# Step table moved from DRAM into SBUF at half the group capacity, with two edge-gate buffers folded into the accumulator's spare columns

A Trainium2 kernel in raw Bass, reviewed for correctness before it was run.

## The reference

~~~python
import numpy as np
import jax
import jax.numpy as jnp
def _softmax(x, axis=-1):
    return jax.nn.softmax(x, axis=axis)
def _gelu(x):
    return jax.nn.gelu(x, approximate=True)
def _silu(x):
    return jax.nn.silu(x)
def _sigmoid(x):
    return jax.nn.sigmoid(x)
def _layernorm(x, axis=-1, eps=1e-05):
    m = jnp.mean(x, axis=axis, keepdims=True)
    v = jnp.var(x, axis=axis, keepdims=True)
    return (x - m) / jnp.sqrt(v + eps)
def _scatter_add(tgt, idx, src, axis=0):
    return tgt.at[idx].add(src)
def _segment_sum(src, seg, n):
    return jax.ops.segment_sum(src, seg, n)
kernel_name = 'mk_gnn_resnorm_d4_gnn_r8_777f32'
def setup_inputs(seed: int=0):
    np.random.seed(seed)
    _w = jnp.asarray
    def _rec_inputs():
        import jax
        import jax.numpy as jnp
        _gk = jax.random.key(seed)
        x = -0.000202 + 1 * jax.random.normal(jax.random.fold_in(_gk, 1), (6250, 128), jnp.float32)
        _s = jax.random.randint(jax.random.fold_in(_gk, 2), (50000,), 0, 6250, jnp.int32)
        _d = jax.random.randint(jax.random.fold_in(_gk, 3), (50000,), 0, 6250, jnp.int32)
        _loop = jnp.arange(6250, dtype=jnp.int32)
        src = jnp.concatenate([_s, _d, _loop])
        dst = jnp.concatenate([_d, _s, _loop])
        _o = jnp.argsort(dst, stable=True)
        src = src[_o]
        dst = dst[_o]
        edge_attr_128 = -5.16925e-05 + 1.00005 * jax.random.normal(jax.random.fold_in(_gk, 12), (106250, 128), jnp.float32)
        node_vec = -0.00396605 + 0.997609 * jax.random.normal(jax.random.fold_in(_gk, 14), (6250,), jnp.float32)
        return (x, src, dst, edge_attr_128, node_vec)
    x, src, dst, edge_attr_128, node_vec = _rec_inputs()
    def _L0_gnn_setup():
        import jax, jax.numpy as jnp
        import numpy as np
        N_NODES = 6250
        N_EDGES = 100000
        IN_CH = 128
        OUT_CH = 128
        key = jax.random.key(seed)
        k1, k2, k3, k4 = jax.random.split(key, 4)
        x = jax.random.normal(k1, (N_NODES, IN_CH), dtype=jnp.float32)
        edge_index = jax.random.randint(k2, (2, N_EDGES), 0, N_NODES, dtype=jnp.int64)
        W = jax.random.normal(k3, (OUT_CH, IN_CH), dtype=jnp.float32) / np.sqrt(IN_CH)
        b = jax.random.normal(k4, (OUT_CH,), dtype=jnp.float32) * 0.01
        agg_weight = jnp.ones((1,), dtype=jnp.float32)
        return {'x': x, 'edge_index': edge_index, 'W': W, 'b': b, 'agg_weight': agg_weight}
    _L0_gnn_all = _L0_gnn_setup()
    _L0_gnn_in = {k: v for k, v in _L0_gnn_all.items() if k in ('W', 'b', 'agg_weight')}
    del _L0_gnn_all
    def _L1_gnn_setup():
        import jax, jax.numpy as jnp
        import numpy as np
        N = 12500
        E = 200000
        D = 128
        NEG_SLOPE = 0.2
        def _edge_softmax(logits, dst, n):
            m = jax.ops.segment_max(logits, dst, num_segments=n)
            ex = jnp.exp(logits - m[dst])
            denom = jax.ops.segment_sum(ex, dst, num_segments=n)
            return ex / denom[dst]
        key = jax.random.key(seed)
        ks = jax.random.split(key, 8)
        s = 1.0 / np.sqrt(D)
        return {'feat': jax.random.normal(ks[0], (N, D), dtype=jnp.float32), 'simi_weight': jax.random.normal(ks[1], (N,), dtype=jnp.float32), 'W_homo': jax.random.normal(ks[2], (D, D), dtype=jnp.float32) * s, 'b_homo': jnp.zeros((D,), dtype=jnp.float32), 'W_hete': jax.random.normal(ks[3], (D, D), dtype=jnp.float32) * s, 'b_hete': jnp.zeros((D,), dtype=jnp.float32), 'W_self': jax.random.normal(ks[4], (D, D), dtype=jnp.float32) * s, 'b_self': jnp.zeros((D,), dtype=jnp.float32), 'src_idx': jax.random.randint(ks[5], (E,), 0, N, dtype=jnp.int32), 'dst_idx': jax.random.randint(ks[6], (E,), 0, N, dtype=jnp.int32)}
    _L1_gnn_all = _L1_gnn_setup()
    _L1_gnn_in = {k: v for k, v in _L1_gnn_all.items() if k in ('W_homo', 'b_homo', 'W_hete', 'b_hete', 'W_self', 'b_self')}
    del _L1_gnn_all
    def _L2_gnn_setup():
        import jax, jax.numpy as jnp
        import numpy as np
        N = 12500
        E = 125000
        D = 128
        OUT = 128
        key = jax.random.key(seed)
        k1, k2, k3, k4, k5 = jax.random.split(key, 5)
        feats = jax.random.normal(k1, (N, D), dtype=jnp.float32)
        src = jax.random.randint(k2, (E,), 0, N, dtype=jnp.int32)
        dst = jax.random.randint(k3, (E,), 0, N, dtype=jnp.int32)
        W = jax.random.normal(k4, (OUT, 3 * D), dtype=jnp.float32) * np.float32(1.0 / np.sqrt(3 * D))
        b = jax.random.normal(k5, (OUT,), dtype=jnp.float32) * np.float32(0.01)
        return {'feats': feats, 'W': W, 'b': b, 'src': src, 'dst': dst}
    _L2_gnn_all = _L2_gnn_setup()
    _L2_gnn_in = {k: v for k, v in _L2_gnn_all.items() if k in ('W', 'b')}
    del _L2_gnn_all
    def _L3_gnn_setup():
        import jax, jax.numpy as jnp
        import numpy as np
        N_NODES = 6250
        N_EDGES = 100000
        C = 128
        D = 128
        Z = 2 * C + D
        key = jax.random.key(seed)
        ks = jax.random.split(key, 7)
        x = jax.random.normal(ks[0], (N_NODES, C), dtype=jnp.float32)
        edge_index = jax.random.randint(ks[1], (2, N_EDGES), 0, N_NODES, dtype=jnp.int64)
        edge_attr = jax.random.normal(ks[2], (N_EDGES, D), dtype=jnp.float32)
        s = 1.0 / np.sqrt(Z)
        W_f = jax.random.uniform(ks[3], (Z, C), dtype=jnp.float32, minval=-s, maxval=s)
        b_f = jax.random.uniform(ks[4], (C,), dtype=jnp.float32, minval=-s, maxval=s)
        W_s = jax.random.uniform(ks[5], (Z, C), dtype=jnp.float32, minval=-s, maxval=s)
        b_s = jax.random.uniform(ks[6], (C,), dtype=jnp.float32, minval=-s, maxval=s)
        return {'x': x, 'edge_index': edge_index, 'edge_attr': edge_attr, 'W_f': W_f, 'b_f': b_f, 'W_s': W_s, 'b_s': b_s}
    _L3_gnn_all = _L3_gnn_setup()
    _L3_gnn_in = {k: v for k, v in _L3_gnn_all.items() if k in ('W_f', 'b_f', 'W_s', 'b_s')}
    del _L3_gnn_all
    return {'x': x, 'src': src, 'dst': dst, 'edge_attr_128': edge_attr_128, 'node_vec': node_vec, 'L0_gnn_W': _L0_gnn_in['W'], 'L0_gnn_b': _L0_gnn_in['b'], 'L0_gnn_agg_weight': _L0_gnn_in['agg_weight'], 'L1_gnn_W_homo': _L1_gnn_in['W_homo'], 'L1_gnn_b_homo': _L1_gnn_in['b_homo'], 'L1_gnn_W_hete': _L1_gnn_in['W_hete'], 'L1_gnn_b_hete': _L1_gnn_in['b_hete'], 'L1_gnn_W_self': _L1_gnn_in['W_self'], 'L1_gnn_b_self': _L1_gnn_in['b_self'], 'L2_gnn_W': _L2_gnn_in['W'], 'L2_gnn_b': _L2_gnn_in['b'], 'L3_gnn_W_f': _L3_gnn_in['W_f'], 'L3_gnn_b_f': _L3_gnn_in['b_f'], 'L3_gnn_W_s': _L3_gnn_in['W_s'], 'L3_gnn_b_s': _L3_gnn_in['b_s']}
def reference(x, src, dst, edge_attr_128, node_vec, L0_gnn_W, L0_gnn_b, L0_gnn_agg_weight, L1_gnn_W_homo, L1_gnn_b_homo, L1_gnn_W_hete, L1_gnn_b_hete, L1_gnn_W_self, L1_gnn_b_self, L2_gnn_W, L2_gnn_b, L3_gnn_W_f, L3_gnn_b_f, L3_gnn_W_s, L3_gnn_b_s):
    import jax
    import jax.numpy as jnp
    def _L0_gnn_ref(x, edge_index, W, b, agg_weight):
        import jax, jax.numpy as jnp
        import numpy as np
        N_NODES = 6250
        N_EDGES = 100000
        IN_CH = 128
        OUT_CH = 128
        row, col = (edge_index[0], edge_index[1])
        messages = jnp.einsum('ei,oi->eo', x[col], W) + b
        out = jax.ops.segment_sum(messages * agg_weight, row, num_segments=x.shape[0])
        return out
    def _L1_gnn_ref(feat, simi_weight, W_homo, b_homo, W_hete, b_hete, W_self, b_self, src_idx, dst_idx):
        import jax, jax.numpy as jnp
        import numpy as np
        N = 12500
        E = 200000
        D = 128
        NEG_SLOPE = 0.2
        def _edge_softmax(logits, dst, n):
            m = jax.ops.segment_max(logits, dst, num_segments=n)
            ex = jnp.exp(logits - m[dst])
            denom = jax.ops.segment_sum(ex, dst, num_segments=n)
            return ex / denom[dst]
        n = feat.shape[0]
        e = simi_weight[src_idx]
        lrelu = lambda x: jnp.where(x > 0, x, NEG_SLOPE * x)
        a_homo = _edge_softmax(lrelu(e), dst_idx, n)
        a_hete = _edge_softmax(lrelu(-e), dst_idx, n)
        mask = e > 0
        w_homo = jnp.where(mask, a_homo, 0.0)
        w_hete = jnp.where(mask, 0.0, a_hete)
        fsrc = feat[src_idx]
        neigh_homo = jax.ops.segment_sum(fsrc * w_homo[:, None], dst_idx, num_segments=n)
        neigh_hete = jax.ops.segment_sum(fsrc * w_hete[:, None], dst_idx, num_segments=n)
        h_neigh = neigh_homo @ W_homo + b_homo + (neigh_hete @ W_hete + b_hete)
        return feat @ W_self + b_self + h_neigh
    def _L2_gnn_ref(feats, W, b, src, dst):
        import jax, jax.numpy as jnp
        import numpy as np
        N = 12500
        E = 125000
        D = 128
        OUT = 128
        n = feats.shape[0]
        msg_sum = jax.ops.segment_sum(feats[src], dst, num_segments=n)
        deg = jax.ops.segment_sum(jnp.ones(src.shape, feats.dtype), dst, num_segments=n)
        h = msg_sum / jnp.maximum(deg, 1.0)[:, None]
        concat_ftrs = jnp.concatenate([feats, h, feats], axis=1)
        ftrs = jnp.tanh(concat_ftrs @ W.T + b)
        ftrs = ftrs / jnp.linalg.norm(ftrs)
        return ftrs
    def _L3_gnn_ref(x, edge_index, edge_attr, W_f, b_f, W_s, b_s):
        import jax, jax.numpy as jnp
        import numpy as np
        N_NODES = 6250
        N_EDGES = 100000
        C = 128
        D = 128
        Z = 2 * C + D
        src = edge_index[0]
        dst = edge_index[1]
        z = jnp.concatenate([x[dst], x[src], edge_attr], axis=-1)
        gate = jax.nn.sigmoid(z @ W_f + b_f)
        core = jax.nn.softplus(z @ W_s + b_s)
        msg = gate * core
        agg = jax.ops.segment_sum(msg, dst, num_segments=x.shape[0])
        return x + agg
    edge_index = jnp.stack([src, dst])
    x = _layernorm(x + _L0_gnn_ref(x, edge_index, L0_gnn_W, L0_gnn_b, L0_gnn_agg_weight), axis=-1)
    x = _layernorm(x + _L1_gnn_ref(x, node_vec, L1_gnn_W_homo, L1_gnn_b_homo, L1_gnn_W_hete, L1_gnn_b_hete, L1_gnn_W_self, L1_gnn_b_self, src, dst), axis=-1)
    x = _layernorm(x + _L2_gnn_ref(x, L2_gnn_W, L2_gnn_b, src, dst), axis=-1)
    x = _layernorm(x + _L3_gnn_ref(x, edge_index, edge_attr_128, L3_gnn_W_f, L3_gnn_b_f, L3_gnn_W_s, L3_gnn_b_s), axis=-1)
    return x
_drawn_inputs = setup_inputs
def setup_inputs(seed=0):
    import zlib
    import numpy as np
    out = dict(_drawn_inputs(seed))
    spreads = {'L1_gnn_b_homo': (0.0, 0.1), 'L1_gnn_b_hete': (0.0, 0.1), 'L1_gnn_b_self': (0.0, 0.1)}
    factors = {}
    for name, (base, spread) in spreads.items():
        noise = np.random.default_rng([zlib.crc32(name.encode()), seed]).standard_normal(out[name].shape)
        drawn = base * np.exp(spread * noise) if base else spread * noise
        out[name] = jnp.asarray(drawn.astype(out[name].dtype))
    for name, factor in factors.items():
        out[name] = (out[name] * factor).astype(out[name].dtype)
    return out
~~~

## The kernel before

This version passed the check below.

Parts that the change does not touch are left out, as marked.

~~~python
import concourse.bass as bass
from concourse import mybir
from contextlib import ExitStack
F32 = mybir.dt.float32
BF16 = mybir.dt.bfloat16
I32 = mybir.dt.int32
ALU = mybir.AluOpType
ACT = mybir.ActivationFunctionType
AX = mybir.AxisListType
REDUCE_MAX = bass.bass_isa.ReduceOp.max
REDUCE_ADD = bass.bass_isa.ReduceOp.add
P = 128
D = 128
NODES = 6250
EDGES = 106250
WINDOWS = 50
NODES_PAD = WINDOWS * P
NOWHERE = NODES_PAD
TILES = -(-EDGES // P)
EMPTY_TILE = TILES
TILES_PAD = TILES + 1
TILE_ROWS = -(-TILES // P)
HALF = 4
STEPS = 2 * HALF
GROUPS_PER_PARTITION = 2
GROUPS_MAX = P * GROUPS_PER_PARTITION
assert (GROUPS_MAX - 2) * STEPS >= 2 * (TILES + WINDOWS)
ROW_PARTS = 4
STEP_COLUMNS = (GROUPS_PER_PARTITION + 1) * STEPS
TABLES = 4
SCATTER_ROWS = NODES_PAD + P
TILE_CODE = 64
FAR = 1000.0
EPS = 1e-5
SLOPE = 0.2
SOFT_RANGE = 60.0
LOWEST = -3.0e38
EXP_LN_SET = 6
class Memory:
    def __init__(self, nc, ctx):
        def sb(name, shape, dtype=F32):
            return ctx.enter_context(nc.sbuf_tensor(name, shape, dtype))
        self.nc = nc
        self.turn = ctx.enter_context(nc.semaphore("turn"))
        self.projection = sems(nc, ctx, *("project_" + s for s in (
            "transposed", "copied", "summed", "sums_free", "prepared", "first_staged", "others_staged",
            "staged_free")))
# ... lines 48 to 50 left out
        self.v = sb("v", [P, WINDOWS])
        self.acc = sb("acc", [P, WINDOWS, 2 * D + 2])
        self.nodes = sb("nodes", [P, 51, 2 * D + 2])
        self.src_i = sb("src_i", [P, TILES_PAD], I32)
        self.src_f = sb("src_f", [P, TILES_PAD])
        self.dst_f = sb("dst_f", [P, TILES_PAD])
        self.window_base = sb("window_base", [P, WINDOWS])
        self.column = sb("column", [P, P])
        self.lane = sb("lane", [P, 1])
        self.ident = sb("ident", [P, P])
        self.shift = sb("shift", [P, WINDOWS, 2])
        self.v_top = sb("v_top", [P, 2])
        self.groups = sb("groups", [P, 1], I32)
        self.passes = sb("passes", [P, 4], I32)
        self.agg = sb("agg", [P, 1])
        self.xt = sb("xt", [P, 2, 3, P])
        self.w0 = sb("w0", [P, D])
        self.w1 = sb("w1", [P, 3, D])
        self.w2 = sb("w2", [P, 3, D])
        self.w3 = sb("w3", [P, 3, 2 * D])
        self.b0 = sb("b0", [P, D])
        self.b1 = sb("b1", [P, 3, D])
        self.b2 = sb("b2", [P, D])
        self.b3 = sb("b3", [P, 2 * D])
        self.steps = nc.dram_tensor("steps", [GROUPS_MAX, ROW_PARTS * STEPS], I32).ap()
        self.partial = [nc.dram_tensor(f"partial{i}", [SCATTER_ROWS, D], F32).ap() for i in range(TABLES)]
        self.x_rows = nc.dram_tensor("x_rows", [NODES_PAD, D + 2], F32).ap()
        self.weighted_rows = nc.dram_tensor("weighted_rows", [NODES_PAD, 2 * D + 2], F32).ap()
        self.b_rows = nc.dram_tensor("b_rows", [NODES_PAD, 2 * D], F32).ap()
def sems(nc, ctx, *names):
    return [ctx.enter_context(nc.semaphore(n)) for n in names]
def by_window(rows):
    return rows.rearrange("(w p) d -> p w d", p=P)
def step_registers(eng, mem, name, group, windows=False, tiles=False, before=False):
    limits = [WINDOWS - 1] * STEPS + [TILES_PAD - 1] * STEPS + [WINDOWS - 1] * STEPS
    asked = [k for k, on in enumerate((windows, tiles, before)) if on]
    first, end = asked[0] * STEPS, (asked[-1] + 1) * STEPS
    regs = [eng.alloc_register(f"{name}{u}") for u in range(first, end)]
    if not isinstance(group, int):
        group = mem.nc.s_assert_within(group, 0, GROUPS_MAX - 1, skip_runtime_bounds_check_because=(
            "a group is at most the one after the last, and group_count() is GROUPS_MAX - 2 at most"))
    eng.load(regs, mem.steps[bass.ds(group, 1), first:end])
    values = [eng.snap(r, donate=True, min_val=0, max_val=limits[u]) for u, r in zip(range(first, end), regs)]
    return [values[k * STEPS - first:(k + 1) * STEPS - first] for k in range(asked[0], asked[-1] + 1)]
def group_count(eng, mem):
    return eng.value_load(mem.groups[0:1, 0:1], min_val=1, max_val=GROUPS_MAX - 2)
def all_groups(eng, mem):
    return group_count(eng, mem), 0
def groups_if_wide(eng, mem):
    return [eng.value_load(mem.passes[0:1, k:k + 1], min_val=0, max_val=GROUPS_MAX - 2) for k in range(2)]
def groups_unless_wide(eng, mem):
    return [eng.value_load(mem.passes[0:1, k:k + 1], min_val=k == 2, max_val=GROUPS_MAX - 2) for k in range(2, 4)]
def window(ap, w):
    return ap[:, bass.ds(w, 1), :].rearrange("p a b -> p (a b)")
def phase_setup(nc, mem, a):
    with ExitStack() as ctx:
        def sb(name, shape, dtype=F32):
            return ctx.enter_context(nc.sbuf_tensor(name, shape, dtype))
        dst_i = sb("dst_i", [P, TILES_PAD], I32)
        lane_i = sb("lane_i", [P, 1], I32)
        column_i = sb("column_i", [P, P], I32)
        base_i = sb("base_i", [P, WINDOWS], I32)
        tile_i = sb("tile_i", [P, TILE_ROWS], I32)
        step_i = sb("step_i", [P, STEP_COLUMNS], I32)
        tile_dst = sb("tile_dst", [P, TILE_ROWS, P], I32)
        v_in = sb("v_in", [P, WINDOWS])
        tile_no = sb("tile_no", [P, TILE_ROWS])
# ... lines 118 to 122 left out
        over_all = sb("over_all", [P, 2 * WINDOWS + 2])
        count = sb("count", [P, WINDOWS])
        ended = sb("ended", [P, WINDOWS])
        jump = sb("jump", [P, WINDOWS])
        ones = sb("ones", [P, WINDOWS])
        step_f = sb("step_f", [P, STEP_COLUMNS])
        code = sb("code", [P, STEP_COLUMNS])
        part = sb("part", [P, STEP_COLUMNS])
        code_i = sb("code_i", [P, STEP_COLUMNS], I32)
        decoded = sb("decoded", [P, GROUPS_PER_PARTITION, ROW_PARTS, STEPS], I32)
        small = sb("small", [P, 4])
        (indices_in, tiles_in, nodes_in, const_made, link, edges_ready, all_reduced,
         zeros_made, steps_made, stored) = sems(
            nc, ctx, "indices_in", "tiles_in", "nodes_in", "const_made", "setup_link", "edges_ready",
            "all_reduced", "zeros_made", "steps_made", "setup_stored")
        with nc.Block() as block:
            @block.sync
            def _(sp):
                sp.dma_start(tile_dst[:], a["dst_tiles"]).then_inc(tiles_in, 16)
                sp.dma_start(v_in[:], a["node_vec_cols"]).then_inc(tiles_in, 16)
                sp.dma_start(mem.src_i[:], a["src_cols"]).then_inc(indices_in, 16)
                sp.dma_start(dst_i[:], a["dst_cols"]).then_inc(indices_in, 16)
                sp.dma_start(mem.x, by_window(a["x"])).then_inc(nodes_in, 16)
                sp.dma_start(mem.agg[:], a["L0_gnn_agg_weight"].broadcast_to([P, 1])).then_inc(nodes_in, 16)
# ... lines 147 to 150 left out
                    sp.dma_start(mem.b1[:, j, :], a["L1_b_" + name].broadcast_to([P, D])).then_inc(nodes_in, 16)
                for dst, name in ((mem.b0, "L0_b"), (mem.b2, "L2_b"), (mem.b3, "L3_b")):
                    sp.dma_start(dst[:], a[name].broadcast_to(list(dst.shape))).then_inc(nodes_in, 16)
                sp.wait_ge(zeros_made, 1)
                for table in mem.partial:
                    sp.dma_start(table.rearrange("(p r) d -> p (r d)", p=P),
                                 mem.nodes[:].rearrange("p w d -> p (w d)")[:, 0:SCATTER_ROWS // P * D]
                                 ).then_inc(stored, 16)
                sp.wait_ge(steps_made, 1)
                sp.dma_start(mem.steps.rearrange("(p g) s -> p (g s)", p=P),
                             decoded[:].rearrange("p g k s -> p (g k s)")).then_inc(stored, 16)
                sp.wait_ge(nodes_in, 16 * 14)
                sp.wait_ge(stored, 16 * (TABLES + 1))
            @block.gpsimd
            def _(pool):
                pool.iota(lane_i[:], [[0, 1]], base=0, channel_multiplier=1)
                pool.iota(column_i[:], [[1, P]], base=0, channel_multiplier=0)
                pool.iota(base_i[:], [[P, WINDOWS]], base=0, channel_multiplier=0)
                pool.iota(tile_i[:], [[P, TILE_ROWS]], base=0, channel_multiplier=1)
                pool.iota(step_i[:], [[1, STEP_COLUMNS]], base=-STEPS,
                          channel_multiplier=GROUPS_PER_PARTITION * STEPS).then_inc(const_made, 1)
                pool.memset(mem.nodes[:], 0.0).then_inc(zeros_made, 1)
                pool.wait_ge(edges_ready, 1)
                pool.partition_all_reduce(over_all[:], first_last[:], P, REDUCE_MAX).then_inc(all_reduced, 1)
            @block.vector
            def _(dve):
# ... lines 177 to 213 left out
                nc.vector.tensor_copy(mem.dst_f[:], dst_i[:])
                dve.wait_ge(all_reduced, 1)
                last1, far_first = over_all[:, 0:WINDOWS], over_all[:, WINDOWS:2 * WINDOWS]
                v_top = over_all[:, 2 * WINDOWS:2 * WINDOWS + 2]
# ... lines 218 to 233 left out
                                                    ALU.is_ge, ALU.mult))
                    link_op(nc.vector.tensor_tensor(code[:], code[:], part[:], ALU.add))
                total = ended[:, WINDOWS - 1:WINDOWS]
                link_op(nc.vector.scalar_tensor_tensor(code[:], step_f[:], total, code[:], ALU.is_lt, ALU.mult))
                link_op(nc.vector.tensor_scalar(part[:], step_f[:], total, float(TILE_CODE * EMPTY_TILE + WINDOWS - 1),
                                                ALU.is_ge, ALU.mult))
                link_op(nc.vector.tensor_tensor(code_i[:], code[:], part[:], ALU.add))
                coded = code_i[:].rearrange("p (g s) -> p g s", s=STEPS)
                now, before = coded[:, 1:GROUPS_PER_PARTITION + 1, :], coded[:, 0:GROUPS_PER_PARTITION, :]
                nc.vector.memset(decoded[:, :, 3, :], 0)
                nc.vector.tensor_scalar(decoded[:, :, 0, :], now, TILE_CODE - 1, None, ALU.bitwise_and)
                nc.vector.tensor_scalar(decoded[:, :, 2, :], before, TILE_CODE - 1, None, ALU.bitwise_and)
                nc.vector.tensor_scalar(decoded[:, :, 1, :], now, 6, None,
                                        ALU.logical_shift_right).then_inc(steps_made, 1)
                link_op(nc.vector.tensor_scalar(small[:, 0:1], total, float(STEPS - 1), float(STEPS), ALU.add, ALU.max))
                link_op(nc.vector.tensor_scalar(small[:, 0:1], small[:, 0:1], float((GROUPS_MAX - 2) * STEPS), None,
                                                ALU.min))
                link_op(nc.vector.tensor_copy(mem.groups[:], small[:, 0:1]))
                link_op(nc.vector.tensor_scalar(mem.groups[:], mem.groups[:], 3, None, ALU.logical_shift_right))
# ... lines 253 to 264 left out
def phase_project(nc, mem, name, sources, products, width, finish, prepare=None):
    with ExitStack() as ctx:
        def ps(tag, shape):
            return [ctx.enter_context(nc.psum_tensor(f"{name}_{tag}{s}", shape, F32)) for s in range(2)]
        turned, sums = ps("turned", [P, len(sources), P]), ps("sums", [P, width])
        staged = ctx.enter_context(nc.sbuf_tensor(f"{name}_staged", [P, 2, len(sources), P], F32))
        transposed, copied, summed, sums_free, prepared, first_staged, others_staged, staged_free = mem.projection
# ... lines 272 to 274 left out
        with nc.Block() as block:
            @block.gpsimd
            def _(pool):
                pool.wait_ge(prepared, mem.projections)
                with pool.Fori(0, passes) as i:
                    for s in range(2):
                        pool.wait_ge(staged_free, before + 2 * i + s + 1)
                        pool.sem_inc(mem.turn, 1)
                        pool.tensor_copy(staged[:, s, 0:1, :], sources[0][:, bass.ds(2 * i + s, 1), :]
                                         ).then_inc(first_staged, 1)
            @block.tensor
            def _(pe):
                if before == 0:
                    pe.sem_inc(staged_free, 2)
                def turn(w, s):
                    pe.wait_ge(first_staged, before + w + 1)
                    pe.wait_ge(others_staged, before + w + 1)
                    for j in range(len(sources)):
                        last = nc.tensor.transpose(turned[s][:, j, :], staged[:, s, j, :], mem.ident[:])
                    last.then_inc(transposed, 1)
                def multiply(w, s):
                    pe.wait_ge(copied, before + w + 1)
                    pe.wait_ge(sums_free, before + w + 1)
                    for k, (j, weight) in enumerate(products):
                        last = nc.tensor.matmul(sums[s][:], mem.xt[:, s, j, :], weight,
                                                start=(k == 0), stop=(k == len(products) - 1))
                    last.then_inc(summed, 1)
                turn(0, 0)
# ... lines 303 to 310 left out
            def _(act):
                with act.Fori(0, passes) as i:
                    for s in range(2):
                        act.wait_ge(transposed, before + 2 * i + s + 1)
                        act.sem_inc(staged_free, 1)
                        nc.scalar.activation(mem.xt[:, s, 0:len(sources), :], turned[s][:],
                                             ACT.Copy).then_inc(copied, 1)
            @block.vector
            def _(dve):
                def stage(w, s):
                    if len(sources) == 1:
                        dve.sem_inc(others_staged, 1)
                        return
# ... lines 324 to 343 left out
CHUNK = 10
def phase_norm(nc, mem, name, before, store, load=None):
    chunks = [slice(c, c + CHUNK) for c in range(0, WINDOWS, CHUNK)]
    with ExitStack() as ctx:
        total = ctx.enter_context(nc.sbuf_tensor(f"{name}_total", [P, WINDOWS], F32))
        mean = ctx.enter_context(nc.sbuf_tensor(f"{name}_mean", [P, WINDOWS], F32))
        square = ctx.enter_context(nc.sbuf_tensor(f"{name}_square", [P, WINDOWS], F32))
        var = ctx.enter_context(nc.sbuf_tensor(f"{name}_var", [P, WINDOWS], F32))
        sigma = ctx.enter_context(nc.sbuf_tensor(f"{name}_sigma", [P, WINDOWS], F32))
        scale = ctx.enter_context(nc.sbuf_tensor(f"{name}_scale", [P, WINDOWS], F32))
# ... lines 354 to 358 left out
        with nc.Block() as block:
# ... lines 360 to 392 left out
            def _(sp):
# ... lines 394 to 397 left out
                for n, c in enumerate(chunks):
# ... lines 399 to 402 left out
                    sp.dma_start(by_window(rows[first:first + whole * P, :]),
                                 source[:, c.start:c.start + whole, :]).then_inc(stored, 16)
                    sent += 1
                    if first + whole * P < end:
                        rest = end - first - whole * P
                        sp.dma_start(rows[first + whole * P:end, :],
                                     source[0:rest, c.start + whole, :]).then_inc(stored, 16)
                        sent += 1
                        break
                sp.wait_ge(stored, 16 * sent)
def phase_scatter(nc, mem, src_rows):
    with ExitStack() as ctx:
        def sb(name, shape, dtype=F32):
            return ctx.enter_context(nc.sbuf_tensor(name, shape, dtype))
        def pair(name):
            return [ctx.enter_context(nc.psum_tensor(f"{name}{h}", [P, HALF, P], F32)) for h in range(2)]
# ... lines 419 to 437 left out
        with nc.Block() as block:
# ... lines 439 to 505 left out
            def _(act):
# ... lines 507 to 517 left out
                with act.Fori(0, n) as g:
                    (t,) = step_registers(act, mem, "s0_act", g, tiles=True)
                    for h in range(2):
# ... lines 521 to 537 left out
                        half = slice(HALF * h, HALF * h + HALF)
                        nc.scalar.activation(rows[:, half], place[:, half], ACT.Copy).then_inc(rows_made, 1)
                copy_tiles(2 * n, 1)
            @block.gpsimd
# ... lines 542 to 562 left out
BANK = 512
BATCH = 2
BATCHES = STEPS // BATCH
# ... lines 566 to 576 left out
def phase_sum(nc, mem, name, table, features, zero, count):
    with ExitStack() as ctx:
        def sb(tag, shape, dtype=F32):
            return ctx.enter_context(nc.sbuf_tensor(f"{name}_{tag}", shape, dtype))
# ... lines 581 to 585 left out
        sums_ps = [ctx.enter_context(nc.psum_tensor(f"{name}_sums_ps{q}", [P, BATCH, pitch], F32))
# ... lines 587 to 590 left out
        with nc.Block() as block:
# ... lines 592 to 615 left out
            def _(dve):
# ... lines 617 to 621 left out
                def add_sums(j, q, windows):
                    dve.wait_ge(summed, j + BATCHES - 1)
                    for i, u in enumerate(steps_of(q)):
                        dve.wait_ge(added, BATCH * j + i + 1)
                        acc = window(mem.acc[:, :, 0:width], windows[u])
                        nc.vector.tensor_tensor(acc, acc, sums_ps[q][:, i, 0:width], ALU.add).then_inc(added, 1)
                n, first = count(dve, mem)
                with dve.Fori(0, n) as g:
# ... lines 630 to 650 left out
def phase_weigh(nc, mem):
    with ExitStack() as ctx:
        minus_v = ctx.enter_context(nc.sbuf_tensor("weigh_minus_v", [P, WINDOWS], F32))
        logits = ctx.enter_context(nc.sbuf_tensor("weigh_logits", [P, WINDOWS, 2], F32))
        taken = ctx.enter_context(nc.sbuf_tensor("weigh_taken", [P, WINDOWS, 2], F32))
# ... lines 656 to 659 left out
        with nc.Block() as block:
# ... lines 661 to 686 left out
            def _(sp):
                sp.wait_ge(weights_made, 1)
                for n, c in enumerate(chunks):
                    sp.wait_ge(homo_made, n + 1)
                    sp.dma_start(by_window(mem.weighted_rows[c.start * P:c.stop * P, :]),
                                 mem.nodes[:, c, :]).then_inc(stored, 16)
                sp.wait_ge(stored, 16 * len(chunks))
def phase_maxima(nc, mem, v_rows, count):
    with ExitStack() as ctx:
        def sb(name, shape, dtype=F32):
            return ctx.enter_context(nc.sbuf_tensor("max_" + name, shape, dtype))
# ... lines 698 to 704 left out
        only_ps = [ctx.enter_context(nc.psum_tensor(f"max_only_ps{k}", [P, 2, P], F32)) for k in range(STEPS)]
# ... lines 706 to 777 left out
def phase_attend(nc, mem, v_rows, count):
    with ExitStack() as ctx:
        def sb(name, shape, dtype=F32):
            return ctx.enter_context(nc.sbuf_tensor("s1_" + name, shape, dtype))
        def ps(name, shape):
            return ctx.enter_context(nc.psum_tensor("s1_" + name, shape, F32))
# ... lines 784 to 802 left out
        with nc.Block() as block:
            @block.gpsimd
            def _(pool):
                n, first = count(pool, mem)
                with pool.If(n > 0):
                    with pool.Fori(0, n) as g:
                        pool.wait_ge(index_in, g + 1)
                        pool.sem_inc(mem.turn, 1)
                        for u in range(STEPS):
                            place = bass.IndirectOffsetOnAxis(ap=index[:, u:u + 1], axis=0)
                            pool.indirect_dma_start(rows[:, u, :], None, mem.x_rows, place).then_inc(rows_in, 16)
                            pool.indirect_dma_start(v[:, u:u + 1], None, v_rows, place).then_inc(rows_in, 16)
            @block.scalar
            def _(act):
                n, first = count(act, mem)
                with act.If(n > 0):
                    act.sem_inc(summed, 1)
                    with act.Fori(0, n) as g:
# ... lines 821 to 826 left out
                        for h in range(2):
                            last = nc.scalar.activation(into_t[:, HALF * h:HALF * h + HALF, :], into_t_ps[h][:], ACT.Copy)
                        last.then_inc(turned_copied, 1)
                        act.wait_ge(exp_in, g + 1)
                        nc.scalar.activation(weight[:], logits[:], ACT.Exp).then_inc(weights_made, 1)
            @block.vector
            def _(dve):
                n, first = count(dve, mem)
                nc.vector.memset(mem.acc[:], 0.0).then_inc(added, 1)
                with dve.If(n > 0):
                    with dve.Fori(0, n) as g:
                        w, t = step_registers(dve, mem, "s1_dve", g + first, windows=True, tiles=True)
                        dve.wait_ge(summed, g + 1)
                        for u in range(STEPS):
                            last = nc.vector.tensor_scalar(into[:, u, :], mem.column[:], mem.window_base[:, bass.ds(w[u], 1)],
                                                           mem.dst_f[:, bass.ds(t[u], 1)], ALU.add, ALU.is_equal)
                        last.then_inc(onehots, 1)
                        dve.wait_ge(rows_in, 32 * STEPS * (g + 1))
# ... lines 845 to 862 left out
                        for u in range(STEPS):
                            for k in range(2):
                                last = nc.vector.tensor_scalar(weighted[:, u, k * D:k * D + D], rows[:, u, 0:D],
                                                               taken[:, u, k:k + 1], None, ALU.mult)
                        last.then_inc(messages, 1)
                        dve.wait_ge(summed, g + 2)
                        for u in range(STEPS):
                            dve.wait_ge(added, STEPS * g + u + 1)
                            acc = window(mem.acc[:, :, 0:2 * D], w[u])
                            small = window(mem.acc[:, :, 2 * D:2 * D + 2], w[u])
                            nc.vector.tensor_tensor(acc, acc, sums_ps[u // 2][:, u % 2, :], ALU.add)
                            nc.vector.tensor_tensor(small, small, weights_ps[:, u, :], ALU.add).then_inc(added, 1)
            @block.tensor
            def _(pe):
                n, first = count(pe, mem)
                with pe.If(n > 0):
                    with pe.Fori(0, n) as g:
# ... lines 880 to 885 left out
                        for u in range(STEPS):
                            last = nc.tensor.matmul(shift_ps[u // HALF][:, u % HALF, :], into_t[:, u, :],
                                                    window(mem.shift, w[u]), start=True, stop=True)
                        last.then_inc(shifts, 1)
# ... lines 890 to 897 left out
def phase_gate(nc, mem, edge_attr):
    with ExitStack() as ctx:
        def sb(name, shape, dtype=F32):
            return ctx.enter_context(nc.sbuf_tensor("s3_" + name, shape, dtype))
        def pair(name, shape):
            return [ctx.enter_context(nc.psum_tensor(f"s3_{name}{k}", shape, F32)) for k in range(2)]
        index = sb("index", [P, STEPS], I32)
        rows = sb("rows", [P, STEPS, 2 * D])
        into = sb("into", [P, STEPS, P])
        into_t = sb("into_t", [P, STEPS, P])
        edge = sb("edge", [P, STEPS, P])
        z = sb("z", [P, STEPS, 2 * D])
        soft = mem.acc[:, 0:2 * STEPS, D:2 * D].rearrange("p (s k) d -> p s k d", k=2)
        into_t_ps, z_ps, sums_ps = (pair("into_t_ps", [P, BATCH, P]), pair("z_ps", [P, BATCH, BANK]),
                                    pair("sums_ps", [P, BATCH, D]))
        (cleared, index_in, onehots, turned, turned_copied, products, z_made, abs_made, exp_made, log_made,
         soft_made, gate_made, messages, summed, added) = sems(
            nc, ctx, *("s3_" + n for n in (
                "cleared", "index_in", "onehots", "turned", "turned_copied", "products", "z_made", "abs_made",
                "exp_made", "log_made", "soft_made", "gate_made", "messages", "summed", "added")))
        rows_in = sems(nc, ctx, *(f"s3_rows_in{q}" for q in range(BATCHES)))
        edge_in = sems(nc, ctx, *(f"s3_edge_in{q}" for q in range(BATCHES)))
        Z_CREDIT, PRODUCT_CREDIT = 3, 4
        def span(q):
            q %= BATCHES
            return slice(BATCH * q, BATCH * q + BATCH)
        def halves(ap):
            return ap.rearrange("p s (k d) -> p s k d", k=2)
        with nc.Block() as block:
            @block.gpsimd
            def _(pool):
                pool.memset(mem.acc[:, :, 0:D], 0.0).then_inc(cleared, 1)
                n = group_count(pool, mem)
                pool.wait_ge(cleared, 2)
                with pool.Fori(0, n + 1) as g:
                    for q in range(BATCHES):
                        j = BATCHES * g + q
                        pool.wait_ge(index_in, j + 1)
                        pool.wait_ge(z_made, j + 1)
                        pool.sem_inc(mem.turn, 1)
                        for u in steps_of(q):
                            pool.indirect_dma_start(rows[:, u, :], None, mem.b_rows,
                                                    bass.IndirectOffsetOnAxis(ap=index[:, u:u + 1], axis=0)
                                                    ).then_inc(rows_in[q], 16)
            @block.sync
            def _(sp):
                n = group_count(sp, mem)
                with sp.Fori(0, n + 1) as g:
                    (t,) = step_registers(sp, mem, "s3_sp", g, tiles=True)
                    for q in range(BATCHES):
                        sp.wait_ge(products, BATCHES * g + q + 1)
                        for u in steps_of(q):
                            sp.dma_start(edge[:, u, :], edge_attr[:, bass.ds(t[u] * P, P)]).then_inc(edge_in[q], 16)
            @block.scalar
            def _(act):
# ... lines 953 to 956 left out
                act.sem_inc(gate_made, 1)
                n = group_count(act, mem)
                act.add_instruction(mybir.InstLoadActFuncSet(name=nc.get_next_instruction_name(),
                                                             act_func_set_id=EXP_LN_SET, engine=act.engine))
                with act.Fori(0, n + 1) as g:
                    (t,) = step_registers(act, mem, "s3_act", g + 1, tiles=True)
                    for q in range(BATCHES):
                        j = BATCHES * g + q
                        last, gate = soft[:, span(q - 1), :, :], soft[:, span(q - 2), 0, :]
                        act.wait_ge(turned, j + 1)
                        nc.scalar.activation(into_t[:, span(q), :], into_t_ps[q % 2][:],
                                             ACT.Copy).then_inc(turned_copied, 1)
                        act.wait_ge(rows_in[q], 16 * BATCH * (g + 1))
                        copy_indices(nc, mem, index, q, t).then_inc(index_in, 1)
                        act.wait_ge(z_made, j + 1 + Z_CREDIT)
                        nc.scalar.activation(last, halves(z[:, span(q - 1), :]), ACT.Abs).then_inc(abs_made, 1)
                        act.wait_ge(soft_made, j + 1)
                        nc.scalar.activation(gate, gate, ACT.Exp, scale=-1.0).then_inc(gate_made, 1)
                        act.wait_ge(abs_made, j + 1)
                        nc.scalar.activation(last, last, ACT.Exp, scale=-1.0).then_inc(exp_made, 1)
                        act.wait_ge(exp_made, j + 1)
                        nc.scalar.activation(last, last, ACT.Ln, bias=1.0).then_inc(log_made, 1)
            @block.vector
            def _(dve):
                for buffer in (rows, into, z, sums_ps[0], sums_ps[1], z_ps[0], z_ps[1], soft):
                    last = nc.vector.memset(buffer if isinstance(buffer, bass.AP) else buffer[:], 0.0)
                last.then_inc(cleared, 1)
                dve.wait_ge(cleared, 2)
                dve.sem_inc(added, 1)
                dve.sem_inc(z_made, Z_CREDIT)
                n = group_count(dve, mem)
                with dve.Fori(0, n + 1) as g:
                    w, t, w_before = step_registers(dve, mem, "s3_dve", g, windows=True, tiles=True, before=True)
                    def add_sums(q, i):
                        acc = window(mem.acc[:, :, 0:D], w_before[BATCH * q + i])
                        nc.vector.tensor_tensor(acc, acc, sums_ps[q % 2][:, i, :], ALU.add).then_inc(added, 1)
                    for q in range(BATCHES):
                        j = BATCHES * g + q
                        dve.wait_ge(summed, j + 1)
                        build_onehots(nc, mem, into, q, w, t).then_inc(onehots, 1)
                        dve.wait_ge(added, BATCH * j + 1)
                        add_sums(q, 0)
                        dve.wait_ge(gate_made, j + 1)
                        gate, core = soft[:, span(q - 3), 0, :], soft[:, span(q - 3), 1, :]
                        nc.vector.tensor_tensor(core, core, gate, ALU.mult).then_inc(messages, 1)
                        dve.wait_ge(products, j + PRODUCT_CREDIT)
                        dve.wait_ge(index_in, j + BATCHES)
                        nc.vector.tensor_tensor(z[:, span(q - 1), :], rows[:, span(q - 1), :],
                                                z_ps[(q - 1) % 2][:, :, 0:2 * D], ALU.add).then_inc(z_made, 1)
                        dve.wait_ge(added, BATCH * j + 2)
                        add_sums(q, 1)
                        dve.wait_ge(log_made, j + 1)
                        older = soft[:, span(q - 2), :, :]
                        nc.vector.scalar_tensor_tensor(older, halves(z[:, span(q - 2), :]), 0.0, older,
                                                       ALU.max, ALU.add).then_inc(soft_made, 1)
            @block.tensor
            def _(pe):
                pe.sem_inc(products, PRODUCT_CREDIT)
                pe.sem_inc(summed, 1)
                n = group_count(pe, mem)
                with pe.Fori(0, n + 1) as g:
                    (w,) = step_registers(pe, mem, "s3_pe", g, windows=True)
                    for q in range(BATCHES):
                        j = BATCHES * g + q
                        pe.wait_ge(edge_in[q], 16 * BATCH * (g + 1))
                        pe.wait_ge(z_made, j + Z_CREDIT)
                        for i, u in enumerate(steps_of(q)):
                            nc.tensor.matmul(z_ps[q % 2][:, i, 0:2 * D], edge[:, u, :], mem.w3[:, 2, :], start=True, stop=False)
                        pe.wait_ge(onehots, j + 1)
                        for i, u in enumerate(steps_of(q)):
# ... lines 1027 to 1036 left out
                        for i, u in enumerate(steps_of(q)):
                            last = nc.tensor.matmul(z_ps[q % 2][:, i, 0:2 * D], into_t[:, u, :],
                                                    window(mem.nodes[:, :, 0:2 * D], w[u]), start=False, stop=True)
                        last.then_inc(products, 1)
def layer0(nc, mem, a):
# ... lines 1042 to 1044 left out
    def message(dve, w, sums):
        return nc.vector.scalar_tensor_tensor(mem.nodes[:, bass.ds(w, 1), 0:D].rearrange("p a b -> p (a b)"), sums[:],
                                              mem.agg[:], mem.b0[:], ALU.mult, ALU.add)
    with nc.semaphore("bias_scaled") as scaled:
        phase_project(nc, mem, "p0", [mem.x], [(0, mem.w0[:])], D, message, scale_bias)
    phase_scatter(nc, mem, a["src_rows"])
    places = [mem.acc[:, :, 0:D], mem.acc[:, :, D:2 * D],
              mem.nodes[:, 0:WINDOWS, 0:D], mem.nodes[:, 0:WINDOWS, D:2 * D]]
    with ExitStack() as ctx:
        (partials_added,) = sems(nc, ctx, "partials_added")
        partials_in = sems(nc, ctx, *(f"partials_in{n}" for n in range(WINDOWS // CHUNK)))
        def load_partials(sp, chunks):
            for n, c in enumerate(chunks):
# ... lines 1058 to 1067 left out
def layer1(nc, mem, a):
# ... lines 1069 to 1072 left out
    with ExitStack() as ctx:
        inverse = ctx.enter_context(nc.sbuf_tensor("l1_inverse", [P, WINDOWS, 2], F32))
        (link,) = sems(nc, ctx, "l1_link")
        shape = [P, WINDOWS, D]
        def normalise(dve):
            weights = mem.acc[:, :, 2 * D:2 * D + 2]
            nc.vector.tensor_scalar(weights, weights, 1e-30, None, ALU.max).then_inc(link, 1)
            nc.vector.tensor_tensor(mem.b1[:, 0, :], mem.b1[:, 0, :], mem.b1[:, 1, :], ALU.add).then_inc(link, 1)
# ... lines 1081 to 1084 left out
            for j in range(2):
                part = mem.acc[:, :, j * D:j * D + D]
                nc.vector.tensor_tensor(part, part, inverse[:, :, j].unsqueeze(2).broadcast_to(shape),
                                        ALU.mult).then_inc(link, 1)
# ... lines 1089 to 1100 left out
def layer2(nc, mem):
    phase_sum(nc, mem, "s2", mem.x_rows, D, True, all_groups)
    with ExitStack() as ctx:
        def sb(name, shape):
            return ctx.enter_context(nc.sbuf_tensor("l2_" + name, shape, F32))
# ... lines 1106 to 1159 left out
def layer3(nc, mem, a, out):
    with ExitStack() as ctx:
# ... lines 1162 to 1171 left out
        with nc.Block() as block:
            @block.sync
            def _(sp):
                sp.dma_start(by_window(mem.b_rows), mem.acc[:, :, 0:2 * D]).then_inc(stored, 16)
                sp.wait_ge(stored, 16)
        phase_gate(nc, mem, a["edge_attr"])
        def add_acc(dve, n, c):
# ... lines 1179 to 1190 left out
def kernel(**inputs):
    import numpy as np
    import concourse.bacc as bacc
    from concourse.bass_utils import run_bass_kernel_spmd
    def edges(name, fill, rows):
        a = np.asarray(inputs[name])
        return np.concatenate([a, np.full(rows * P - EDGES, fill, a.dtype)]).reshape(rows, P)
# ... lines 1198 to 1230 left out
    a = {n: nc.dram_tensor(n, v.shape, mybir.dt.from_np(v.dtype), kind="ExternalInput").ap()
         for n, v in arrays.items()}
    out = nc.dram_tensor("out", (NODES, D), F32, kind="ExternalOutput").ap()
# ... lines 1234 to 1237 left out
~~~

## The change

The engines that need a group's window or tile numbers load them into registers at the top of their group loops. The table is now kept in one SBUF partition, so that these loads no longer go to DRAM. It is decoded across partitions, stored to a DRAM scratch, and read back as a single row of 128 groups of 24 numbers. To pay for its 12 KiB, `z` and `into_t` of the gate phase move into columns `D:2*D` of `mem.acc`, beside `soft`.

~~~diff
--- before.py
+++ after.py
@@ -21,12 +21,12 @@
 TILES_PAD = TILES + 1
 TILE_ROWS = -(-TILES // P)
 HALF = 4
 STEPS = 2 * HALF
-GROUPS_PER_PARTITION = 2
+GROUPS_PER_PARTITION = 1
 GROUPS_MAX = P * GROUPS_PER_PARTITION
-assert (GROUPS_MAX - 2) * STEPS >= 2 * (TILES + WINDOWS)
-ROW_PARTS = 4
+assert (GROUPS_MAX - 2) * STEPS >= TILES + WINDOWS
+ROW = 3 * STEPS
 STEP_COLUMNS = (GROUPS_PER_PARTITION + 1) * STEPS
 TABLES = 4
 SCATTER_ROWS = NODES_PAD + P
 TILE_CODE = 64
@@ -59,8 +59,9 @@
         self.lane = sb("lane", [P, 1])
         self.ident = sb("ident", [P, P])
         self.shift = sb("shift", [P, WINDOWS, 2])
         self.v_top = sb("v_top", [P, 2])
+        self.steps = sb("steps", [1, GROUPS_MAX * ROW], I32)
         self.groups = sb("groups", [P, 1], I32)
         self.passes = sb("passes", [P, 4], I32)
         self.agg = sb("agg", [P, 1])
         self.xt = sb("xt", [P, 2, 3, P])
@@ -71,9 +72,9 @@
         self.b0 = sb("b0", [P, D])
         self.b1 = sb("b1", [P, 3, D])
         self.b2 = sb("b2", [P, D])
         self.b3 = sb("b3", [P, 2 * D])
-        self.steps = nc.dram_tensor("steps", [GROUPS_MAX, ROW_PARTS * STEPS], I32).ap()
+        self.step_rows = nc.dram_tensor("step_rows", [GROUPS_MAX, ROW], I32).ap()
         self.partial = [nc.dram_tensor(f"partial{i}", [SCATTER_ROWS, D], F32).ap() for i in range(TABLES)]
         self.x_rows = nc.dram_tensor("x_rows", [NODES_PAD, D + 2], F32).ap()
         self.weighted_rows = nc.dram_tensor("weighted_rows", [NODES_PAD, 2 * D + 2], F32).ap()
         self.b_rows = nc.dram_tensor("b_rows", [NODES_PAD, 2 * D], F32).ap()
@@ -85,12 +86,13 @@
     limits = [WINDOWS - 1] * STEPS + [TILES_PAD - 1] * STEPS + [WINDOWS - 1] * STEPS
     asked = [k for k, on in enumerate((windows, tiles, before)) if on]
     first, end = asked[0] * STEPS, (asked[-1] + 1) * STEPS
     regs = [eng.alloc_register(f"{name}{u}") for u in range(first, end)]
+    start = group * ROW + first
     if not isinstance(group, int):
-        group = mem.nc.s_assert_within(group, 0, GROUPS_MAX - 1, skip_runtime_bounds_check_because=(
-            "a group is at most the one after the last, and group_count() is GROUPS_MAX - 2 at most"))
-    eng.load(regs, mem.steps[bass.ds(group, 1), first:end])
+        start = mem.nc.s_assert_within(start, 0, GROUPS_MAX * ROW - len(regs), skip_runtime_bounds_check_because=(
+            "a group is at most the one after the last, and there are GROUPS_MAX - 2 at most"))
+    eng.load(regs, mem.steps[0:1, bass.ds(start, len(regs))])
     values = [eng.snap(r, donate=True, min_val=0, max_val=limits[u]) for u, r in zip(range(first, end), regs)]
     return [values[k * STEPS - first:(k + 1) * STEPS - first] for k in range(asked[0], asked[-1] + 1)]
 def group_count(eng, mem):
     return eng.value_load(mem.groups[0:1, 0:1], min_val=1, max_val=GROUPS_MAX - 2)
@@ -128,14 +130,14 @@
         step_f = sb("step_f", [P, STEP_COLUMNS])
         code = sb("code", [P, STEP_COLUMNS])
         part = sb("part", [P, STEP_COLUMNS])
         code_i = sb("code_i", [P, STEP_COLUMNS], I32)
-        decoded = sb("decoded", [P, GROUPS_PER_PARTITION, ROW_PARTS, STEPS], I32)
+        decoded = sb("decoded", [P, GROUPS_PER_PARTITION, ROW // STEPS, STEPS], I32)
         small = sb("small", [P, 4])
         (indices_in, tiles_in, nodes_in, const_made, link, edges_ready, all_reduced,
-         zeros_made, steps_made, stored) = sems(
+         zeros_made, steps_made, rows_stored, stored) = sems(
             nc, ctx, "indices_in", "tiles_in", "nodes_in", "const_made", "setup_link", "edges_ready",
-            "all_reduced", "zeros_made", "steps_made", "setup_stored")
+            "all_reduced", "zeros_made", "steps_made", "step_rows_stored", "setup_stored")
         with nc.Block() as block:
             @block.sync
             def _(sp):
                 sp.dma_start(tile_dst[:], a["dst_tiles"]).then_inc(tiles_in, 16)
@@ -156,10 +158,12 @@
                     sp.dma_start(table.rearrange("(p r) d -> p (r d)", p=P),
                                  mem.nodes[:].rearrange("p w d -> p (w d)")[:, 0:SCATTER_ROWS // P * D]
                                  ).then_inc(stored, 16)
                 sp.wait_ge(steps_made, 1)
-                sp.dma_start(mem.steps.rearrange("(p g) s -> p (g s)", p=P),
-                             decoded[:].rearrange("p g k s -> p (g k s)")).then_inc(stored, 16)
+                sp.dma_start(mem.step_rows.rearrange("(p g) s -> p (g s)", p=P),
+                             decoded[:].rearrange("p g k s -> p (g k s)")).then_inc(rows_stored, 16)
+                sp.wait_ge(rows_stored, 16)
+                sp.dma_start(mem.steps[:], mem.step_rows.rearrange("(o g) s -> o (g s)", o=1)).then_inc(stored, 16)
                 sp.wait_ge(nodes_in, 16 * 14)
                 sp.wait_ge(stored, 16 * (TABLES + 1))
             @block.gpsimd
             def _(pool):
@@ -239,9 +243,8 @@
                                                 ALU.is_ge, ALU.mult))
                 link_op(nc.vector.tensor_tensor(code_i[:], code[:], part[:], ALU.add))
                 coded = code_i[:].rearrange("p (g s) -> p g s", s=STEPS)
                 now, before = coded[:, 1:GROUPS_PER_PARTITION + 1, :], coded[:, 0:GROUPS_PER_PARTITION, :]
-                nc.vector.memset(decoded[:, :, 3, :], 0)
                 nc.vector.tensor_scalar(decoded[:, :, 0, :], now, TILE_CODE - 1, None, ALU.bitwise_and)
                 nc.vector.tensor_scalar(decoded[:, :, 2, :], before, TILE_CODE - 1, None, ALU.bitwise_and)
                 nc.vector.tensor_scalar(decoded[:, :, 1, :], now, 6, None,
                                         ALU.logical_shift_right).then_inc(steps_made, 1)
@@ -903,12 +906,12 @@
             return [ctx.enter_context(nc.psum_tensor(f"s3_{name}{k}", shape, F32)) for k in range(2)]
         index = sb("index", [P, STEPS], I32)
         rows = sb("rows", [P, STEPS, 2 * D])
         into = sb("into", [P, STEPS, P])
-        into_t = sb("into_t", [P, STEPS, P])
         edge = sb("edge", [P, STEPS, P])
-        z = sb("z", [P, STEPS, 2 * D])
         soft = mem.acc[:, 0:2 * STEPS, D:2 * D].rearrange("p (s k) d -> p s k d", k=2)
+        z = mem.acc[:, 2 * STEPS:4 * STEPS, D:2 * D].rearrange("p (s k) d -> p s k d", k=2)
+        into_t = mem.acc[:, 4 * STEPS:5 * STEPS, D:2 * D]
         into_t_ps, z_ps, sums_ps = (pair("into_t_ps", [P, BATCH, P]), pair("z_ps", [P, BATCH, BANK]),
                                     pair("sums_ps", [P, BATCH, D]))
         (cleared, index_in, onehots, turned, turned_copied, products, z_made, abs_made, exp_made, log_made,
          soft_made, gate_made, messages, summed, added) = sems(
@@ -968,9 +971,9 @@
                                              ACT.Copy).then_inc(turned_copied, 1)
                         act.wait_ge(rows_in[q], 16 * BATCH * (g + 1))
                         copy_indices(nc, mem, index, q, t).then_inc(index_in, 1)
                         act.wait_ge(z_made, j + 1 + Z_CREDIT)
-                        nc.scalar.activation(last, halves(z[:, span(q - 1), :]), ACT.Abs).then_inc(abs_made, 1)
+                        nc.scalar.activation(last, z[:, span(q - 1), :, :], ACT.Abs).then_inc(abs_made, 1)
                         act.wait_ge(soft_made, j + 1)
                         nc.scalar.activation(gate, gate, ACT.Exp, scale=-1.0).then_inc(gate_made, 1)
                         act.wait_ge(abs_made, j + 1)
                         nc.scalar.activation(last, last, ACT.Exp, scale=-1.0).then_inc(exp_made, 1)
@@ -1000,15 +1003,15 @@
                         gate, core = soft[:, span(q - 3), 0, :], soft[:, span(q - 3), 1, :]
                         nc.vector.tensor_tensor(core, core, gate, ALU.mult).then_inc(messages, 1)
                         dve.wait_ge(products, j + PRODUCT_CREDIT)
                         dve.wait_ge(index_in, j + BATCHES)
-                        nc.vector.tensor_tensor(z[:, span(q - 1), :], rows[:, span(q - 1), :],
-                                                z_ps[(q - 1) % 2][:, :, 0:2 * D], ALU.add).then_inc(z_made, 1)
+                        nc.vector.tensor_tensor(z[:, span(q - 1), :, :], halves(rows[:, span(q - 1), :]),
+                                                halves(z_ps[(q - 1) % 2][:, :, 0:2 * D]), ALU.add).then_inc(z_made, 1)
                         dve.wait_ge(added, BATCH * j + 2)
                         add_sums(q, 1)
                         dve.wait_ge(log_made, j + 1)
                         older = soft[:, span(q - 2), :, :]
-                        nc.vector.scalar_tensor_tensor(older, halves(z[:, span(q - 2), :]), 0.0, older,
+                        nc.vector.scalar_tensor_tensor(older, z[:, span(q - 2), :, :], 0.0, older,
                                                        ALU.max, ALU.add).then_inc(soft_made, 1)
             @block.tensor
             def _(pe):
                 pe.sem_inc(products, PRODUCT_CREDIT)
~~~

## The check

The check is the build for the chip, then a run in the instruction-level simulator with its race detector on. The run must end, and the outputs must be finite and agree with the reference within bounds. The ways it can end:

A. it passes
B. a data race: two accesses to the same memory (SBUF, PSUM or DRAM) that nothing orders, a PSUM bank conflict among them
C. a semaphore race: a wait that different increments can meet, or an increment or clear that is not ordered with a wait and can change what the wait sees
D. deadlock or hang: instructions wait on each other for ever, whether the build finds the cycle, the simulator stops, or the run times out
E. NaN or inf turns up in an output or on the way
F. wrong values: finite, but they differ from the reference by more than the check allows
G. a read of memory that was never written or still holds another tile's data, or an access out of bounds
H. the build refuses the kernel: no space, an operand or instruction that the hardware rules do not allow, or a check of the builder such as low-precision accumulation
I. the chip stops the program with an error

## The review, before the run

**Table capacity.** `TILES` is 831 and `WINDOWS` is 50. Destinations are sorted, so there are at most 831 + 49 = 880 (window, tile) steps, or 110 groups. The clip `(GROUPS_MAX - 2) * STEPS` is 1008, so nothing real is cut off. The gate reads furthest: ACT loads group `g + 1` with `g` up to `n`, which is group 111 of 128. The dropped factor of two was slack as far as the shown code tells.

**Table layout.** With one group per partition, `step_i` gives partition p the steps 8p-8 to 8p+7. `now` is columns 8 to 15 and `before` is columns 0 to 7, as the `base` and `channel_multiplier` require. `decoded` is [128, 1, 3, 8]. All three parts are written, so the removed memset of part 3 leaves no hole. Each partition's 24 numbers become row p of `step_rows`, and the flattened row puts group g at `g * ROW`.

**Index bounds.** `start = group * ROW + first` is at most 127·24 = 3048 for 24 registers, and the limit is 3072 - 24 = 3048. For tiles only it is 3056 against 3064. For windows and tiles it is 3048 against 3056. Multiplying loop values by constants is already done elsewhere (`t[u] * P`).

**Setup ordering.** DVE's last decode increments `steps_made`, and SP then stores `decoded`. `sp.wait_ge(rows_stored, 16)` separates that store from the DMA that reads `step_rows`. The new semaphore has one increment source. `stored` gets four zero-table DMAs and one table DMA, 80 in all, equal to `16 * (TABLES + 1)`. SP waits for it before the block ends, and later phases only read `mem.steps`. All 3072 words are written.

**Aliasing in `mem.acc`, the main risk.** `soft` holds windows 0–15, `z` holds 16–31 and `into_t` holds 32–39, all in columns 128–255. These ranges are disjoint. The sums, `add_sums` and the Pool memset use only columns `0:D`. The earlier DMA of `mem.acc[:, :, 0:2 * D]` to `b_rows` is finished by `sp.wait_ge(stored, 16)` in a separate block. Strided sharing between `soft` and concurrent `add_sums` already passed the race detector, so interleaved columns alone are not reported.

**Handshakes on the moved buffers.** The waits on `z_made`, `abs_made`, `soft_made`, `turned_copied` and `products` are unchanged, and so is the rotation through `span`. Moving the storage removes no ordering.

**Shapes.** `z` is now [P, 8, 2, 128] with the same gate and core halves that `halves` used to produce. In the add, output, `rows` and `z_ps` are all [P, 2, 2, 128], with at most three free dimensions. The `isinstance(buffer, bass.AP)` test lets `z` be memset as a view. `into_t[:, u, :]` is 128 contiguous floats, so it remains a valid stationary operand. Its first read follows ACT's copy.

**SBUF space.** The table adds 3072·4 = 12288 bytes to every phase. The gate gives back 4096 + 8192 = 12288, so its peak does not change. Estimated persistent storage is about 168 KB, counting about 26 KB for the `x` storage that is not shown. Attention adds about 21 KB, giving roughly 189 KB. The Trainium skill's SBUF page gives about 208 KiB usable. The scatter, maxima and layer 2 allocations are partly hidden, so this rests on an estimate.

**Register loads.** Static loads from SBUF already work on every engine through `value_load(mem.groups...)`. Loading up to 24 registers worked from DRAM. The combination of many registers and a dynamic SBUF column is new. This builder path, together with the space of the hidden phases, deserves the least trust.

**Numerics.** The arithmetic and its order are the same. The largest code, 64·831 + 49 = 53233, is exact in float32.

Chances: A 0.83, B 0.04, C 0.01, D 0.01, E 0.01, F 0.03, G 0.02, H 0.04, I 0.01.

Forecast: A

## The result

The version passed the check.

## Which parts matter

Each of these was run through the same check:

- the change without its part at lines 160 to 243 (from `sp.dma_start(mem.steps.rearrange("(p g) s -> p (g s)", p=P),`) of the kernel before: was refused by the build ("AssertionError: Cannot rearrange SBTensorHandle or PSumTensorHandle across different partitions /   line 1236, in kernel: build(nc, a, out) /   line 1188, in build: phase_setup(nc, mem, a)")
- the change without its part at lines 907 to 972 (from `into_t = sb("into_t", [P, STEPS, P])`) of the kernel before: was refused by the build ("IndexError: too many indices for AP: access pattern is 3-dimensional, but 4 were indexed /   line 1193, in build: layer3(nc, mem, a, out) /   line 1180, in layer3: phase_gate(nc, mem, a["edge_attr"])")

## Why

The version passed with its table in SBUF, half the groups and two gate buffers inside `mem.acc`. The run decides that much. What follows is the reading of why; the slips named in it were not run unless marked.

**Table refill.** SP stores `decoded` to `mem.step_rows`, waits with `sp.wait_ge(rows_stored, 16)`, and then reads it back with `sp.dma_start(mem.steps[:], ...)`. The DMA page of the Trainium skill says two DMAs of one queue are not ordered, and that the full completion increment is the ordering an author has. That wait is therefore what orders the read behind the store. Leaving it out would let the read overtake the store (not run).

**Counts on `stored`.** Four zeroing DMAs and one read-back give 80, which equals `16 * (TABLES + 1)`. Had the first store kept `stored`, nothing would raise `rows_stored`, and SP would wait for ever at `sp.wait_ge(rows_stored, 16)`, before the read-back (not run).

**The detour through DRAM.** The run without the part that begins at the old store was refused: "Cannot rearrange SBTensorHandle or PSumTensorHandle across different partitions". With `mem.steps` an SBUF tensor, the old expression `mem.steps.rearrange("(p g) s -> p (g s)", p=P)` cannot be built. The spread from 128 partitions into one row goes through `step_rows` instead.

**Capacity and bounds.** Sorted destinations give at most 831 + 49 = 880 steps, or 110 groups, below the clip of 126. Of the loads whose group the shown lines fix, the furthest is ACT's `g + 1` in the gate, with `Fori(0, n + 1)`; even at the clip it is group 127. Loads at `g + first` take `first` from lines left out. There, tiles only start at 127·24 + 8 = 3056, below the limit 3072 - 8 = 3064. A range of 24 would start there at 3048, exactly at its limit. One group more of lookahead at the clip would leave the table. The old assertion would not hold at the new size: it needs 1762 steps and 1008 are available.

**Dropped row part.** `ROW` is `3 * STEPS`, and all three parts are written before `steps_made`. Keeping four parts without the removed memset would have stored bytes never written (not run).

**Buffers in `mem.acc`.** `soft` takes windows 0–15, `z` 16–31 and `into_t` 32–39, all in columns `D:2 * D`. `add_sums` and the Pool memset touch `0:D` only. The DMA from `mem.acc[:, :, 0:2 * D]` to `b_rows` is waited for in an earlier block. Starting `z` at window 8 instead of `2 * STEPS` would have put it over `soft` (not run). The waits on `z_made`, `abs_made`, `soft_made` and `log_made` in the shown code stay as they were.

**Rank of `z`.** `z` is now [P, 8, 2, 128], so its users index four dimensions. The run without the part that redefines it was refused with "too many indices for AP: access pattern is 3-dimensional, but 4 were indexed". The declaration and its three uses must move together.

**Not settled.** The second run stopped on an index, after the old declarations had raised no error. Whether the builder checks space at that point is not shown, so it is not settled whether the old gate buffers would still fit beside the 12 KiB table. The waits in the lines left out, such as those around the matmul that reads `into_t`, are not visible. No run isolates the register load from a dynamic SBUF column; the whole version passing shows only that the builder and simulator accept it.

## On a chip

The simulator pass does not show whether register loads from SBUF are faster on the chip, nor how a load of up to 24 registers at a dynamic SBUF column behaves there; nothing shown measures either. The order of the two table DMAs rests on the full completion increment, which the DMA page of the Trainium skill gives as the guarantee on hardware.

## The review in hindsight

The forecast was A, and the version passed. Three steps carried it. The first counted 880 steps and 110 groups against a clip of 1008 and compared three kinds of register load with their limits. The second gave `rows_stored` a single source and `stored` its 80. The third placed `soft`, `z` and `into_t` in disjoint windows, in columns that `add_sums` does not touch.

One sentence is looser than the rest: "Estimated persistent storage is about 168 KB, counting about 26 KB for the `x` storage that is not shown." That is a guess about a hidden line. The review marked it as an estimate and put it among the places of least trust, beside the dynamic load.

On capacity, the review's bound 831 + 49 holds for any sorted destination list, because it does not depend on the drawn edges. Its reservation, "The dropped factor of two was slack as far as the shown code tells", concerns the lines left out, which form part of the step table, and was in place.

## What to carry to other kernels

When a table moves from DRAM into one SBUF partition, recheck three things: the wait between the store and the read-back, the semaphore totals after DMAs are added, and the furthest group any engine loads, its lookahead included. Placing both DMAs on one queue does not order the read-back behind the store; the wait for the store's full completion increment does. When a buffer becomes a view of another tensor with another rank, change its declaration and every index with it, since the run that kept the old declarations and the old `ACT.Abs` use, beside the new uses on DVE, was refused.
